# A change to a kernel

A Trainium2 kernel in raw Bass. Each change is traced through the code before it is run; then its result is given, and at the end why.

## The inputs

From the reference program:

~~~python
kernel_name = 'mk_xattn_ffn_d4_seqx_r8_2e6fd9'
~~~

The reference program's inputs, by name, type and shape:

~~~text
x: float32 [16, 128, 128]
ctx_1024: float32 [16, 128, 128]
mask_BxS2_bk0: bool [16, 128]
L0_xattn_wq: float32 [128, 128]
L0_xattn_bq: float32 [128]
L0_xattn_wk: float32 [128, 128]
L0_xattn_bk: float32 [128]
L0_xattn_wv: float32 [128, 128]
L0_xattn_bv: float32 [128]
L0_xattn_wo: float32 [128, 128]
L0_xattn_bo: float32 [128]
L0_ffn_w_r1: float32 [128, 32]
L0_ffn_b_r1: float32 [32]
L0_ffn_w_r2: float32 [32, 8]
L0_ffn_b_r2: float32 [8]
L0_ffn_w_h1: float32 [128, 32]
L0_ffn_b_h1: float32 [32]
L0_ffn_w_h2: float32 [32, 1]
L0_ffn_b_h2: float32 [1]
L0_ffn_expert_w1: float32 [8, 256, 64]
L0_ffn_expert_b1: float32 [8, 64]
L0_ffn_expert_w2: float32 [8, 64, 384]
L0_ffn_expert_b2: float32 [8, 384]
L0_ffn_w_s1: float32 [256, 64]
L0_ffn_b_s1: float32 [64]
L0_ffn_w_s2: float32 [64, 384]
L0_ffn_b_s2: float32 [384]
L0_ffn_shared_weight: float32 []
L0_ffn_w_f1: float32 [128, 256]
L0_ffn_b_f1: float32 [256]
L0_ffn_w_f2: float32 [256, 128]
L0_ffn_b_f2: float32 [128]
L0_ffn_integration_weight: float32 [128]
L0_ffn_mu: float32 [128]
L1_xattn_Wq: float32 [128, 128]
L1_xattn_bq: float32 [128]
L1_xattn_Wk: float32 [128, 128]
L1_xattn_bk: float32 [128]
L1_xattn_Wv: float32 [128, 128]
L1_xattn_bv: float32 [128]
L1_xattn_Wo: float32 [128, 128]
L1_xattn_bo: float32 [128]
L1_xattn_w1: float32 [64, 3]
L1_xattn_b1: float32 [64]
L1_xattn_w2: float32 [64, 64]
L1_xattn_b2: float32 [64]
L1_xattn_w3: float32 [1, 64]
L1_xattn_b3: float32 [1]
L1_ffn_router_w: float32 [128, 14]
L1_ffn_w1: float32 [14, 128, 256]
L1_ffn_b1: float32 [14, 256]
L1_ffn_w2: float32 [14, 256, 128]
L1_ffn_b2: float32 [14, 128]
L2_xattn_Wq1: float32 [128, 128]
L2_xattn_Wk1: float32 [128, 128]
L2_xattn_Wv1: float32 [128, 128]
L2_xattn_Wq2: float32 [128, 128]
L2_xattn_Wk2: float32 [128, 128]
L2_xattn_Wv2: float32 [128, 128]
L2_xattn_fc1_w: float32 [128, 128]
L2_xattn_fc1_b: float32 [128]
L2_xattn_fc2_w: float32 [128, 128]
L2_xattn_fc2_b: float32 [128]
L2_xattn_ln1_g: float32 [128]
L2_xattn_ln1_b: float32 [128]
L2_xattn_ln2_g: float32 [128]
L2_xattn_ln2_b: float32 [128]
L2_xattn_ln3_g: float32 [128]
L2_xattn_ln3_b: float32 [128]
L2_ffn_w_q: float32 [2048, 128]
L2_ffn_keys: float32 [8, 32, 2, 128]
L2_ffn_expert_down: float32 [1024, 128]
L2_ffn_expert_up: float32 [1024, 128]
L2_ffn_norm_w: float32 [128]
L3_xattn_Wq: float32 [128, 128]
L3_xattn_Wk: float32 [128, 128]
L3_xattn_Wv: float32 [128, 128]
L3_xattn_Wo: float32 [128, 128]
L3_xattn_bo: float32 [128]
L3_ffn_weight: float32 [128, 128]
L3_ffn_gate_w: float32 [8, 128]
L3_ffn_lora_U: float32 [8, 16, 128]
L3_ffn_lora_V: float32 [8, 128, 16]
~~~

## The kernel

This version passes the check below. Parts that the changes do not touch are left out, as marked.

~~~python
import concourse.bass as bass
from concourse import mybir
from contextlib import ExitStack, contextmanager
import math
F32 = mybir.dt.float32
BF16 = mybir.dt.bfloat16
U8 = mybir.dt.uint8
U32 = mybir.dt.uint32
ALU = mybir.AluOpType
ACT = mybir.ActivationFunctionType
AX = mybir.AxisListType
B, S, D = 16, 128, 128
NH, HD = 16, 8
P = 128
T = 2
# ... lines 16 to 26 left out
NCH = B * S // CH
@contextmanager
def cleared_semaphores(nc):
    taken = []
    def new_semaphore(name):
        taken.append(nc.alloc_semaphore(name=name))
# ... lines 33 to 38 left out
        self.place = {}
# ... lines 40 to 63 left out
class Chain:
    def __init__(self, eng, sem, per_pass):
        self.eng, self.sem, self.per_pass = eng, sem, per_pass
        self.i, self.n = 0, 0
    def begin(self, i):
        self.i, self.n = i, 0
    def __call__(self, ins):
        self.n += 1
        ins.then_inc(self.sem, 1)
        self.eng.wait_ge(self.sem, self.i * self.per_pass + self.n)
    def end(self):
        assert self.n == self.per_pass, (self.n, self.per_pass)
def layernorm(nc, m, tag, rms_gain=None):
    x, xnT, identity = m["x"], m["xnT"], m["identity"]
    with cleared_semaphores(nc) as new_semaphore, ExitStack() as ctx:
        def sb(name, shape):
            return ctx.enter_context(nc.sbuf_tensor(f"{tag}_{name}", shape, F32))
        def sem(name):
            return new_semaphore(f"{tag}_{name}")
# ... lines 83 to 90 left out
        pool_step = sem("pool_step")
# ... lines 92 to 153 left out
    x, xnT, ctxT, identity = m["x"], m["xnT"], m["ctxT"], m["identity"]
    PAIRS, KINDS, AHEAD = 2, 4, 5
    with cleared_semaphores(nc) as new_semaphore, ExitStack() as ctx:
        def sb(name, shape):
            return ctx.enter_context(nc.sbuf_tensor(f"{tag}_{name}", shape, F32))
        def ps(name, shape):
            return ctx.enter_context(nc.psum_tensor(f"{tag}_{name}", shape, F32))
        def sem(name):
            return new_semaphore(f"{tag}_{name}")
# ... lines 163 to 183 left out
        o_flipped, flat_stored, out_made, added = sem("o_flipped"), sem("flat_stored"), sem("out_made"), sem("added")
# ... lines 185 to 268 left out
            def flip(b):
                pe.wait_ge(max_taken, 2 * b + 2)
                if b >= 2:
                    pe.wait_ge(v_stored, b - 1)
                if b == 0:
                    pe.wait_ge(stored, KINDS)
                nc.tensor.transpose(side_ps[:, 0, :], neg_max[b % 2][:, :], identity[:, :]).then_inc(max_flipped, 1)
            def weigh(c):
                pe.wait_ge(past_kept if causal else exp_done, 2 * c + 2)
                pe.wait_ge(v_stored, c + 1)
                if c >= 2:
                    pe.wait_ge(added, c - 1)
                for t in range(T):
                    for j in range(J):
                        for g in range(G):
                            ins = mm(o_ps[c % 2][32 * g:32 * g + 32, t, :],
                                     v[c % 2][:, G * t + g, j:j + 2, :].rearrange("p a c -> p (a c)"),
                                     probs[c % 2][:, g, j, t, :], start=(j == 0), stop=(j == J - 1))
                ins.then_inc(pv_done, 1)
            def turn(c):
                pe.wait_ge(o_stored, c + 1)
                for t in range(T):
                    ins = nc.tensor.transpose(o_ps[c % 2][:, T + t, :], o[:, t, :], identity[:, :])
                ins.then_inc(o_turned, 1)
# ... lines 293 to 301 left out
            def project_out(c):
                pe.wait_ge(flat_stored, c + 1)
                mm(o_ps[c % 2][:, 1, :], o_flat[:, :], w["wo"][:, :], start=True, stop=True).then_inc(out_made, 1)
# ... lines 305 to 400 left out
            def add(c):
                dve.wait_ge(bo_added, c // 4 + 1)
                dve.wait_ge(out_made, c + 1)
                V.tensor_tensor(x[:, c, :], x[:, c, :], o_ps[c % 2][:, 1, :], ALU.add).then_inc(added, 1)
# ... lines 405 to 421 left out
        def sb(name, shape):
            m[name] = ctx.enter_context(nc.sbuf_tensor(f"{tag}_{name}", shape, F32))
# ... lines 424 to 434 left out
    x, xnT, ctxT, identity = m["x"], m["xnT"], m["ctxT"], m["identity"]
# ... lines 436 to 438 left out
        def sb(name, shape):
            return ctx.enter_context(nc.sbuf_tensor(f"{tag}_{name}", shape, F32))
        def ps(name, shape):
            return ctx.enter_context(nc.psum_tensor(f"{tag}_{name}", shape, F32))
        def sem(name):
            return new_semaphore(f"{tag}_{name}")
# ... lines 445 to 447 left out
        sums = sb("sums", [P, S])
# ... lines 449 to 455 left out
        summed, sums_stored, sums_turned, sums_kept = sem("summed"), sem("sums_stored"), sem("sums_turned"), sem("sums_kept")
# ... lines 457 to 523 left out
            def flip(b):
                pe.wait_ge(max_taken, 2 * b + 2)
                if b:
                    pe.wait_ge(q_shifted, b)
                else:
                    pe.wait_ge(stored, KINDS)
                nc.tensor.transpose(side_ps[:, 0, :], neg_max[b % 2][:, :], identity[:, :]).then_inc(max_flipped, 1)
# ... lines 531 to 541 left out
            def turn(c):
                pe.wait_ge(sums_stored, c + 1)
                nc.tensor.transpose(sums_ps[c % 2][:, 1, :], sums[:, :], identity[:, :]).then_inc(sums_turned, 1)
# ... lines 545 to 627 left out
        def sb(name, shape):
            return ctx.enter_context(nc.sbuf_tensor(f"{tag}_{name}", shape, F32))
        def ps(name, shape):
            return ctx.enter_context(nc.psum_tensor(f"{tag}_{name}", shape, F32))
# ... lines 632 to 637 left out
        own = sb("own", [P, B, T, HT])
# ... lines 639 to 642 left out
        sums_made, means_made = new_semaphore(f"{tag}_sums_made"), new_semaphore(f"{tag}_means_made")
# ... lines 644 to 707 left out
def attend_tempered(nc, m, w, tag, meanwhile):
    x, ctxT, identity, q_all, k_heads = m["x"], m["ctxT"], m["identity"], m["q_all"], m["k_heads"]
    with cleared_semaphores(nc) as new_semaphore, ExitStack() as ctx:
        def sb(name, shape):
            return ctx.enter_context(nc.sbuf_tensor(f"{tag}_{name}", shape, F32))
        def ps(name, shape):
            return ctx.enter_context(nc.psum_tensor(f"{tag}_{name}", shape, F32))
        def sem(name):
            return new_semaphore(f"{tag}_{name}")
# ... lines 717 to 724 left out
        scored, exp_done = sem("scored"), sem("exp_done")
        v_projected, v_stored, pv_done, o_stored = sem("v_projected"), sem("v_stored"), sem("pv_done"), sem("o_stored")
        o_turned, step, o_scaled = sem("o_turned"), sem("step"), sem("o_scaled")
        o_flipped, flat_stored, out_made, added = sem("o_flipped"), sem("flat_stored"), sem("out_made"), sem("added")
# ... lines 729 to 777 left out
            def turn(c):
                pe.wait_ge(o_stored, c + 1)
                for t in range(T):
                    ins = nc.tensor.transpose(o_ps[c % 2][:, T + t, :], o[:, t, :], identity[:, :])
                ins.then_inc(o_turned, 1)
# ... lines 783 to 786 left out
            def project_out(c):
                pe.wait_ge(flat_stored, c + 1)
                mm(o_ps[c % 2][:, 1, :], o_flat[:, :], w["wo"][:, :], start=True, stop=True).then_inc(out_made, 1)
# ... lines 790 to 852 left out
            def add(c):
                dve.wait_ge(bo_added, c // 4 + 1)
                dve.wait_ge(out_made, c + 1)
                V.tensor_tensor(x[:, c, :], x[:, c, :], o_ps[c % 2][:, 1, :], ALU.add).then_inc(added, 1)
# ... lines 857 to 870 left out
def refine_experts(nc, m, w, tag, meanwhile):
    E, HID, PAIRS, PARTS, ITERS, DT = 8, 64, 4, 3, 2, 0.1
# ... lines 873 to 875 left out
    x, xnT, identity = m["x"], m["xnT"], m["identity"]
    layernorm(nc, m, tag + "_ln")
    with cleared_semaphores(nc) as new_semaphore, ExitStack() as ctx:
        def sb(name, shape, dt=F32):
            return ctx.enter_context(nc.sbuf_tensor(f"{tag}_{name}", shape, dt))
        def sem(name):
            return new_semaphore(f"{tag}_{name}")
        def ps(name):
            return ctx.enter_context(nc.psum_tensor(f"{tag}_{name}", [P, CH], F32))
        route = sb("route", [33, CH])
        logits = sb("logits", [P, 4, E])
        best = sb("best", [P, 4, 8])
# ... lines 888 to 903 left out
        soft, push, keep = sb("soft", [P, CH]), sb("push", [P, CH]), sb("keep", [P, CH])
        moved = sb("moved", [P, CH])
        v_new, move, part = sb("v_new", [P, CH]), sb("move", [P, CH]), sb("part", [P, CH])
# ... lines 907 to 933 left out
        act_step, dve_step = sem("act_step"), sem("dve_step")
# ... lines 935 to 953 left out
        def _(pe):
            def mm(out, lhs, rhs, start=True, stop=True):
                return nc.tensor.matmul(out, lhs, rhs, start=start, stop=stop)
            def hide(i, it, layers, features):
                for n in range(0, len(layers), 2):
                    both = layers[n:n + 2]
# ... lines 960 to 1114 left out
        def _(dve):
# ... lines 1116 to 1133 left out
            with dve.Fori(0, NCH) as i:
# ... lines 1135 to 1236 left out
                xs = x[:, bass.ds(i * 4, 4), :]
# ... lines 1238 to 1240 left out
def top1_experts(nc, m, w, tag, meanwhile):
    E, FT = 14, 2
    NT = E * FT
    RING = 4
    x, xnT, identity = m["x"], m["xnT"], m["identity"]
    layernorm(nc, m, tag + "_ln")
    with cleared_semaphores(nc) as new_semaphore, ExitStack() as ctx:
        def sb(name, shape, dt=F32):
            return ctx.enter_context(nc.sbuf_tensor(f"{tag}_{name}", shape, dt))
        def sem(name):
            return new_semaphore(f"{tag}_{name}")
        def ps(name):
            return ctx.enter_context(nc.psum_tensor(f"{tag}_{name}", [P, CH], F32))
# ... lines 1254 to 1258 left out
        best, best_at, at = sb("best", [P, 4, 8]), sb("best_at", [P, 4, 8], U32), sb("at", [P, 4])
# ... lines 1260 to 1273 left out
        dve_step, act_step = sem("dve_step"), sem("act_step")
# ... lines 1275 to 1282 left out
        def _(pe):
# ... lines 1284 to 1288 left out
            with pe.Fori(0, NCH) as i:
# ... lines 1290 to 1295 left out
                def first(n):
# ... lines 1297 to 1306 left out
                def second(n):
# ... lines 1308 to 1334 left out
        def _(act):
            A = nc.scalar
# ... lines 1337 to 1357 left out
        def _(dve):
# ... lines 1359 to 1362 left out
            with dve.Fori(0, NCH) as i:
# ... lines 1364 to 1393 left out
                for q in range(4):
                    xb = x[:, i * 4 + q, :]
# ... lines 1396 to 1399 left out
def gated_lora(nc, m, w, tag, meanwhile):
    E, R = 8, 16
    x, xnT, identity = m["x"], m["xnT"], m["identity"]
    layernorm(nc, m, tag + "_ln")
    with cleared_semaphores(nc) as new_semaphore, ExitStack() as ctx:
        def sb(name, shape):
            return ctx.enter_context(nc.sbuf_tensor(f"{tag}_{name}", shape, F32))
        def ps(name, shape):
            return ctx.enter_context(nc.psum_tensor(f"{tag}_{name}_ps", shape, F32))
# ... lines 1409 to 1413 left out
        flip_ps, out_ps = ps("flip", [P, 4, S]), [ps(f"out{k}", [P, 4, S]) for k in range(2)]
        gated, projected, below_made, exps_made, step = \
            [new_semaphore(f"{tag}_{n}") for n in ("gated", "projected", "below_made", "exps_made", "step")]
        low_made, flipped, flip_stored, out_made, added = \
            [new_semaphore(f"{tag}_{n}") for n in ("low_made", "flipped", "flip_stored", "out_made", "added")]
# ... lines 1419 to 1423 left out
        def _(pe):
# ... lines 1425 to 1432 left out
            for i in range(NCH):
# ... lines 1434 to 1440 left out
                if i >= 2:
                    pe.wait_ge(added, i - 1)
# ... lines 1443 to 1447 left out
                ins.then_inc(out_made, 1)
        @block.scalar
        def _(act):
            act.wait_ge(below_made, 1)
            nc.scalar.activation(exps[:, :, :], below[:, :, :], ACT.Exp).then_inc(exps_made, 1)
            for i in range(NCH):
                act.wait_ge(flipped, i + 1)
                nc.scalar.copy(low_t[i][:, :, :], flip_ps[:, :, :]).then_inc(flip_stored, 1)
        @block.vector
        def _(dve):
            V = nc.vector
            chain = Chain(dve, step, 0)
            def add(i):
                dve.wait_ge(out_made, i + 1)
                xs = x[:, 4 * i:4 * i + 4, :]
                V.tensor_tensor(xs, xs, out_ps[i % 2][:, :, :], ALU.add).then_inc(added, 1)
# ... lines 1464 to 1467 left out
            V.tensor_tensor(below[:, :, :], gate_ps[:, :, 0:E], each_gate(neg_top), ALU.add).then_inc(below_made, 1)
# ... lines 1469 to 1472 left out
            for i in range(NCH):
                dve.wait_ge(projected, i + 1)
                V.tensor_tensor(low[i].rearrange("p q e r -> p (q e) r"),
                                low_ps[i].rearrange("p q (e r) -> p (q e) r", r=R),
                                gate[:, 4 * i:4 * i + 4, :].rearrange("p q e -> p (q e)").unsqueeze(2)
                                .broadcast_to([P, 4 * E, R]), ALU.mult).then_inc(low_made, 1)
# ... lines 1479 to 1482 left out
def two_attentions(nc, m, w, tag, meanwhile):
    x, xnT, ctxT, identity = m["x"], m["xnT"], m["ctxT"], m["identity"]
    layernorm(nc, m, tag + "_ln")
    with cleared_semaphores(nc) as new_semaphore, ExitStack() as ctx:
# ... lines 1487 to 1492 left out
        def stream(n):
            st = Stream()
            def sb(name, shape):
                return ctx.enter_context(nc.sbuf_tensor(f"{tag}_{name}{n}_sb", shape, F32))
            def sem(name):
                return new_semaphore(f"{tag}_{name}{n}")
# ... lines 1499 to 1509 left out
            st.hid = sb("hid", Q4)
# ... lines 1511 to 1515 left out
            st.stage_made, st.dve_step = sem("stage_made"), sem("dve_step")
# ... lines 1517 to 1532 left out
        def _(pe):
            def each(st, name, i, products):
                st.banks.wait_free(pe, name, i)
                for out, lhs, rhs in products:
                    ins = nc.tensor.matmul(out, lhs, rhs, start=True, stop=True)
                st.banks.fill(ins, name)
            def flip(st, name, i, source):
                st.banks.wait_free(pe, name, i)
                for q in range(4):
                    ins = nc.tensor.transpose(st.banks.bank(name)[:, q, :], source[:, q, :], identity[:, :])
                st.banks.fill(ins, name)
# ... lines 1544 to 1551 left out
            for st in streams:
                for s in st.banks.freed:
                    pe.sem_inc(s, 1)
            with pe.Fori(0, PASSES) as i:
# ... lines 1556 to 1558 left out
                for a in range(2):
# ... lines 1560 to 1573 left out
                    for st in streams:
                        st.banks.wait_freed(pe, f"flip{a}", i)
# ... lines 1576 to 1584 left out
                for st in streams:
                    st.banks.wait_freed(pe, "hid", i)
                    each(st, "fc", i, [(st.banks.bank("fc")[:, q, :], st.hid[:, q, :], w["fc2_w"][:, :]) for q in range(4)])
        @block.scalar
        def _(act):
            A = nc.scalar
# ... lines 1591 to 1593 left out
            with act.Fori(0, PASSES) as i:
                for st in streams:
                    A.copy(st.xc[:, :, :], xnT[:, bass.ds(i * 8 + st.first, 4), :])
                    A.copy(st.ctx_c[:, :, :], ctxT[:, bass.ds(i * 8 + st.first, 4), :]).then_inc(st.inputs_set, 1)
# ... lines 1598 to 1613 left out
                for st in streams:
                    st.banks.wait_filled(act, "hid", i)
# ... lines 1616 to 1618 left out
        def _(dve):
# ... lines 1620 to 1622 left out
            def wide(row):
                return row[:, :].unsqueeze(1).broadcast_to(Q4)
            def norm(st, i, n, out):
# ... lines 1626 to 1642 left out
                V.tensor_tensor(out[:, :, :], z[:, :, :], wide(w[f"ln{n + 1}_b"]), ALU.add).then_inc(st.stage_made, 1)
                dve.wait_ge(st.stage_made, i * 3 + n + 1)
            def steps(st, i):
# ... lines 1646 to 1686 left out
                chain(V.tensor_tensor(z[:, :, :], y[:, :, :], wide(w["fc2_b"]), ALU.add))
                yield from norm(st, i, 2, y)
                xs = x[:, bass.ds(i * 8 + st.first, 4), :]
                chain(V.tensor_tensor(xs, xs, y[:, :, :], ALU.add))
                chain.end()
            with dve.Fori(0, PASSES) as i:
                turns = [steps(st, i) for st in streams]
# ... lines 1694 to 1897 stand in the diff
    return np.ascontiguousarray(bits.astype(np.uint16)).view(np.float32)
def _layout(a):
    import numpy as np
    f = np.float32
    out = {}
    p = np.arange(P)
    out["identity"] = np.eye(P, dtype=f)
    out["ident_bf"] = bf16(np.eye(P))
    neg = np.where(p[None, :] > p[:, None], NEG, 0.0)
    out["future_bf"] = bf16(np.broadcast_to(neg[:, None], (P, 4, P)))
    out["past_bf"] = bf16(np.broadcast_to(neg.T[:, None], (P, 4, P)))
# ... lines 1909 to 1918 left out
    def heads(w):
# ... lines 1920 to 1945 left out
    out["l1_bkj"] = np.where(parity[:, :, None] > 0, out["l1_bk"][:, None, :], 0).reshape(P, J * T)
    out["l3_bk"] = np.where(parity[:, :, None] > 0, out["l3_bk"][:, None, :], 0).reshape(P, J * T)
    full = MASKED / SCORE_SCALE
    of_max, of_mask = (p % 16 >= ROW_MAX) & (p % 16 < ROW_MASK), p % 16 == ROW_MASK
    out["l0_mask_mult"] = np.where(parity > 0, np.where(of_max, 0, np.where(of_mask, full, 1))[:, None], 0).astype(f)
    out["l0_mask_add"] = np.where(parity > 0, np.where(of_max, 1, np.where(of_mask, -full, 0))[:, None], 0).astype(f)
    out["l1_w1"] = a["L1_xattn_w1"].T
    out["l1_b1"] = a["L1_xattn_b1"][:, None]
    out["l1_w2"] = np.concatenate([a["L1_xattn_w2"].T, np.zeros((64, 64), f)], axis=1)
    out["l1_b2"] = a["L1_xattn_b2"][:, None]
    out["l1_w3"] = np.broadcast_to(a["L1_xattn_w3"].T, (64, P))
# ... lines 1957 to 1963 stand in the diff
    return tag if tag in GROUPS else "common"
def pack(arrays):
    import numpy as np
    packed, where, width = {}, {}, {}
    for name, v in arrays.items():
        if v.dtype != np.float32 or name in ALONE:
            packed[name] = np.ascontiguousarray(v)
            continue
        g = group_of(name)
        flat = np.zeros((P, v[0].size), np.float32)
        flat[:v.shape[0]] = v.reshape(v.shape[0], -1)
        where[name] = (g, width.get(g, 0), v.shape)
        width[g] = width.get(g, 0) + flat.shape[1]
        packed.setdefault(g, []).append(flat)
    return {n: np.concatenate(v, axis=1) if isinstance(v, list) else v for n, v in packed.items()}, where
def _layout_ffn(a, out):
# ... lines 1980 to 1983 left out
    E = 8
# ... lines 1985 to 1987 left out
    rows = np.arange(4)[:, None] * 2 + p[None, :] // 64
# ... lines 1989 to 2029 left out
    out["l3f_down"] = a["L3_ffn_lora_U"].reshape(P, P).T
    out["l3f_up"] = a["L3_ffn_lora_V"].transpose(0, 2, 1).reshape(P, P)
    out["iota128"] = np.broadcast_to(np.arange(P, dtype=f), (P, P))
    out["future_f32"] = np.where(p[None, :] > p[:, None], NEG, 0.0).astype(f)
    for n in ("Wq1", "Wk1", "Wv1", "Wq2", "Wk2", "Wv2", "fc1_w", "fc2_w"):
        out["l2_" + n] = a["L2_xattn_" + n]
    out["l2_fc1_b"] = a["L2_xattn_fc1_b"][:, None]
    for n in ("fc2_b", "ln1_g", "ln1_b", "ln2_g", "ln2_b", "ln3_g", "ln3_b"):
        out["l2_" + n] = np.broadcast_to(a["L2_xattn_" + n], (P, P))
# ... lines 2039 to 2048 stand in the diff
        for n, d in dram.items():
            if n in IN_PLACE_OF:
                continue
            shape = list(d.shape)
            for late, early in IN_PLACE_OF.items():
                if n == early:
                    shape[1] = max(shape[1], dram[late].shape[1])
            group[n] = ctx.enter_context(nc.sbuf_tensor(n + "_in", shape, d.dtype))
        for late, early in IN_PLACE_OF.items():
            group[late] = group[early]
        for n, d in dram.items():
            loaded[n] = ctx.enter_context(nc.semaphore(n + "_loaded"))
            if n not in GROUPS and n != "common":
                m[n] = group[n]
        by_group = {g: {} for g in GROUPS + ("common",)}
        for name, (g, first, shape) in where.items():
            size = 1
            for s in shape[1:]:
                size *= s
            ap = group[g][0:shape[0], first:first + size]
            if name.endswith("_bf"):
                ap, shape = ap.bitcast(BF16), shape[:-1] + (2 * shape[-1],)
            if len(shape) > 2:
                axes = "abcd"[:len(shape) - 1]
                ap = ap.rearrange(f"p ({' '.join(axes)}) -> p {' '.join(axes)}", **dict(zip(axes, shape[1:])))
            if g == "common":
# ... lines 2075 to 2080 stand in the diff
            for n in names:
                index = (slice(None), slice(0, dram[n].shape[1])) + tuple(slice(None) for _ in dram[n].shape[2:])
                partitions = slice(0, dram[n].shape[0])
                sp.dma_start(group[n][(partitions,) + index[1:]], dram[n]).then_inc(loaded[n], 16)
        def wait(sp, *names):
            for n in names:
                sp.wait_ge(loaded[n], 16)
        with nc.Block() as block:
            @block.sync
            def _(sp):
                load(sp, "x", "common", "l0", "ctxT", *[n for n in m if n in dram and n not in ALONE])
                wait(sp, "x", "common")
                wait(sp, "l0", "ctxT", *[n for n in m if n in dram and n not in ALONE])
                load(sp, "l0f", "l1", "l1f", "l2", "l3f")
        run = [
            ("l0_xattn", cross_attention, "l0", dict(masked_keys=True), lambda sp: wait(sp, "l0f")),
# ... lines 2097 to 2103 stand in the diff
        ]
        if layers != LAYERS:
            first = [r[2] for r in run if r[0] == layers[0]][0]
            with nc.Block() as block:
                @block.sync
                def _(sp):
                    if first in IN_PLACE_OF:
                        wait(sp, IN_PLACE_OF[first])
                        load(sp, first)
                    wait(sp, first)
# ... lines 2114 to 2116 left out
        with nc.Block() as block:
            @block.sync
            def _(sp):
                sp.dma_start(out, m["x"][:, :, :]).then_inc(stored, 16)
                sp.wait_ge(stored, 16)
def kernel(**inputs):
# ... lines 2123 to 2127 left out
    dram = {n: nc.dram_tensor(f"in_{n}", list(v.shape), mybir.dt.from_np(v.dtype), kind="ExternalInput").ap()
# ... lines 2129 to 2133 left out
~~~

## The check

Each version is built for the chip and then run in the instruction-level simulator with its race detector on. The run must end, and the outputs must be finite and agree with the reference within bounds. A version can fail by a data race, a semaphore race, a deadlock, NaN or inf, wrong values, a read of memory that it has not written, or a refusal by the build. The simulator fills memory that was never written with NaN and refuses most reads of bytes that still belong to an earlier tile.

## Change 1, to the kernel above

~~~diff
--- before.py
+++ after.py
@@ -1694,204 +1694,317 @@
                 while turns:
                     turns = [t for t in turns if next(t, "ended") != "ended"]
 def product_keys(nc, m, w, tag, meanwhile):
-    H, K, DK = 8, 32, 128
-    E = K * K
-    ET = E // P
+    H, K, GB, TERMS = 8, 32, 4, 4
+    KK = K // GB
+    FAR = 1.0e30
     x, xnT, identity = m["x"], m["xnT"], m["identity"]
     layernorm(nc, m, tag + "_ln", rms_gain=w["norm_w"])
     with cleared_semaphores(nc) as new_semaphore, ExitStack() as ctx:
-        def sb(name, shape, dt=F32):
-            return ctx.enter_context(nc.sbuf_tensor(f"{tag}_{name}_sb", shape, dt))
+        def sb(name, shape):
+            return ctx.enter_context(nc.sbuf_tensor(f"{tag}_{name}_sb", shape, F32))
         def sem(name):
             return new_semaphore(f"{tag}_{name}")
         def ps(name, shape):
             return ctx.enter_context(nc.psum_tensor(f"{tag}_{name}", shape, F32))
-        RING = 4
-        fold = sb("fold", [P, H, 2, K])
-        xb = sb("xb", [P, S])
-        sim = [sb(f"sim{r}", [P, H, 2, K]) for r in range(2)]
-        top = sb("top", [P, H, 2, 8])
-        pairs = sb("pairs", [P, H, 8, 8])
-        best = sb("best", [P, H, 8])
-        least = [sb(f"least{r}", [P, H]) for r in range(2)]
-        sums = [sb(f"sums{k}", [P, K, K]) for k in range(RING)]
-        kept = [sb(f"kept{k}", [P, E]) for k in range(RING)]
-        hid, given = sb("hid", [P, ET, S]), sb("given", [P, ET, S])
-        sim_ps, hid_ps, given_ps, out_ps = ps("sim_ps", [P, 512]), ps("hid_ps", [P, ET, S]), ps("given_ps", [P, ET, S]), \
-            ps("out_ps", [P, 512])
-        fold_made, fold_stored, xb_set, scored, sim_stored, sums_made, kept_made, kept_flipped = [
-            sem(n) for n in ("fold_made", "fold_stored", "xb_set", "scored", "sim_stored", "sums_made", "kept_made",
-                             "kept_flipped")]
-        hid_made, hid_stored, given_made, out_made, added, least_made = [
-            sem(n) for n in ("hid_made", "hid_stored", "given_made", "out_made", "added", "least_made")]
-        dve_step = sem("dve_step")
+        spare, taken = m["spare"], [0]
+        def carve(shape):
+            axes = "abcd"[:len(shape)]
+            size = math.prod(shape)
+            part = spare[:, taken[0]:taken[0] + size]
+            taken[0] += size
+            return part.rearrange(f"p ({' '.join(axes)}) -> p {' '.join(axes)}", **dict(zip(axes, shape)))
+        factors = sb("factors", [P, 2, GB, H, TERMS * K])
+        left_t, right_t = sb("left_t", [P, K, S]), sb("right_t", [P, K, S])
+        hid = sb("hid", [P, K, GB, K])
+        fold = carve([H, 2, K])
+        above = carve([2, H, 2 * K])
+        others = [carve([H, K]) for r in range(2)]
+        second_sim = [sb(f"second_sim{r}", [P, H, K]) for r in range(2)]
+        top = [carve([H, 2, 8]) for r in range(2)]
+        pairs, best, least = carve([H, 28]), carve([H, 8]), [carve([H, 1]) for r in range(2)]
+        out_t = carve([GB, S])
+        sim_ps = [ps(f"sim_ps{r}", [P, H, 2, K]) for r in range(2)]
+        turn_ps = [ps(f"turn_ps{r}", [P, 4, S]) for r in range(2)]
+        given_ps = ps("given_ps", [P, 4, 512])
+        fold_stored, sim_made, parts_made, factors_made = [
+            sem(n) for n in ("fold_stored", "sim_made", "parts_made", "factors_made")]
+        turn_filled, turn_freed = [sem(f"turn_filled{k}") for k in range(2)], [sem(f"turn_freed{k}") for k in range(2)]
+        factors_stored, hid_stored, given_made, weighted = [
+            sem(n) for n in ("factors_stored", "hid_stored", "given_made", "weighted")]
+        half_stored, sums_made, above_made = [sem(n) for n in ("half_stored", "sums_made", "above_made")]
+        out_made, out_stored, dve_step, pool_step = [sem(n) for n in ("out_made", "out_stored", "dve_step", "pool_step")]
+        uses = [("fold", 0, 0)] + [("hid", 0, c) for c in range(KK)]
+        for g in range(NCH):
+            uses += [("left", g, c) for c in range(KK)] + [("right", g, c) for c in range(KK)]
+            if g:
+                uses += [("out", g - 1, 0)] + [("hid", g, c) for c in range(KK)]
+        uses += [("out", NCH - 1, 0)]
+        place = {use: n for n, use in enumerate(uses)}
         block = ctx.enter_context(nc.Block())
+        def both(q, left, right, width):
+            whole = factors[:, :, :, :, :]
+            size = GB * H * TERMS * K
+            return bass.AP(whole.tensor, whole.offset + q * H * TERMS * K + left,
+                           [[2 * size, P], [size + right - left, 2], [TERMS * K, H], [1, width]])
+        def turn_bank(use):
+            return turn_ps[place[use] % 2]
+        def wait_turn_free(pe, use):
+            n = place[use]
+            if n >= 2:
+                pe.wait_ge(turn_freed[n % 2], n // 2)
+        def turn_fill(ins, use):
+            ins.then_inc(turn_filled[place[use] % 2], 1)
+        def wait_turn_filled(eng, use):
+            n = place[use]
+            eng.wait_ge(turn_filled[n % 2], n // 2 + 1)
+        def turn_free(ins, use):
+            ins.then_inc(turn_freed[place[use] % 2], 1)
         @block.sync
         def _(sp):
             meanwhile(sp)
         @block.tensor
         def _(pe):
             mm = nc.tensor.matmul
+            def score(b):
+                if b == 0:
+                    pe.wait_ge(fold_stored, 1)
+                if b >= 2:
+                    pe.wait_ge(parts_made, b - 1)
+                mm(sim_ps[b % 2][:, :, :, :], xnT[:, b, :], fold[:, :, :, :], start=True, stop=True).then_inc(sim_made, 1)
+            def hide(g):
+                for c in range(KK):
+                    use = ("hid", g, c)
+                    wait_turn_free(pe, use)
+                    for k in range(4):
+                        for q in range(4):
+                            rows = slice(K * q, K * q + K)
+                            ins = mm(turn_bank(use)[rows, k, :], w["down"][:, 4 * c + k, :],
+                                     xnT[:, GB * g:GB * g + GB, rows], start=True, stop=True)
+                    turn_fill(ins, use)
+            def turn(g):
+                pe.wait_ge(factors_made, GB * g + GB)
+                for side, name in enumerate(("left", "right")):
+                    for c in range(KK):
+                        use = (name, g, c)
+                        wait_turn_free(pe, use)
+                        for k in range(4):
+                            source = factors[:, side].rearrange("p g h (f k) -> p (g h f) k", k=K)[:, :, 4 * c + k]
+                            ins = nc.tensor.transpose(turn_bank(use)[:, k, :], source, identity[:, :])
+                        turn_fill(ins, use)
+            def give(g, q):
+                n = GB * g + q
+                if q == 0:
+                    pe.wait_ge(factors_stored, 2 * KK * (g + 1))
+                    if g:
+                        pe.wait_ge(out_stored, g)
+                if q >= 2:
+                    pe.wait_ge(weighted, n - 1)
+                rows = slice(K * q, K * q + K)
+                given = given_ps[:, 2 * (q % 2):2 * (q % 2) + 2, :].rearrange("p a (t k) -> p (a t) k", k=K)
+                for t in range(K):
+                    for u in range(4):
+                        token = K * u + t
+                        ins = mm(given[K * u:K * u + K, t, :], left_t[rows, :, token], right_t[rows, :, token],
+                                 start=True, stop=True)
+                ins.then_inc(given_made, 1)
+            def project_out(g):
+                pe.wait_ge(weighted, GB * g + GB)
+                for k in range(K):
+                    for u in range(4):
+                        rows = slice(K * u, K * u + K)
+                        ins = mm(given_ps[:, u, 0:S], w["up"][rows, k, :], hid[rows, k, :, :],
+                                 start=(k == 0), stop=(k == K - 1))
+                ins.then_inc(out_made, 1)
+            def finish(g):
+                use = ("out", g, 0)
+                pe.wait_ge(out_stored, g + 1)
+                wait_turn_free(pe, use)
+                for q in range(GB):
+                    ins = nc.tensor.transpose(turn_bank(use)[:, q, :], out_t[:, q, :], identity[:, :])
+                turn_fill(ins, use)
             for h in range(H):
                 for j in range(2):
-                    ins = mm(sim_ps[:, (2 * h + j) * K:(2 * h + j) * K + K], w["w_q"][:, 2 * h + j, :],
-                             w["keys"][:, 2 * h + j, :], start=True, stop=True)
-            ins.then_inc(fold_made, 1)
-            pe.wait_ge(fold_stored, 1)
-            pe.sem_inc(kept_flipped, RING)
-            pe.sem_inc(added, 1)
-            def score(b):
-                pe.wait_ge(xb_set, b + 1)
-                pe.wait_ge(sim_stored, b)
-                mm(sim_ps[:, :], xb[:, :], fold[:, :, :, :], start=True, stop=True).then_inc(scored, 1)
-            def hide(b):
-                for e in range(ET):
-                    ins = mm(hid_ps[:, e, :], w["down"][:, e, :], xnT[:, b, :], start=True, stop=True)
-                ins.then_inc(hid_made, 1)
-            def flip(b, h):
-                pe.wait_ge(kept_made, b * H + h + 1 + RING)
-                for e in range(ET):
-                    ins = mm(given_ps[:, e, :], kept[h % RING][:, P * e:P * e + P], identity[:, :],
-                             start=(h == 0 and e % 4 == 0), stop=(h == H - 1), skip_group_check=True)
-                ins.then_inc(kept_flipped, 1)
-            def batch(b, last=False):
-                for h in range(H):
-                    flip(b, h)
-                    if h == 0 and not last:
-                        score(b + 1)
-                if not last:
-                    pe.wait_ge(hid_stored, b + 1)
-                    hide(b + 1)
-                pe.wait_ge(given_made, b + 1)
-                pe.wait_ge(added, b + 1)
-                for e in range(ET):
-                    ins = mm(out_ps[:, 0:D], given[:, e, :], w["up"][:, e, :], start=(e == 0), stop=(e == ET - 1))
-                ins.then_inc(out_made, 1)
-            pe.wait_ge(xb_set, 1)
-            mm(sim_ps[:, :], xb[:, :], fold[:, :, :, :], start=True, stop=True).then_inc(scored, 1)
+                    ins = mm(turn_bank(("fold", 0, 0)).rearrange("p a s -> p (a s)")[:, (2 * h + j) * K:(2 * h + j) * K + K],
+                             w["w_q"][:, 2 * h + j, :], w["keys"][:, 2 * h + j, :], start=True, stop=True)
+            turn_fill(ins, ("fold", 0, 0))
+            score(0)
+            score(1)
             hide(0)
-            with pe.Fori(0, B - 1) as b:
-                batch(b)
-            batch(B - 1, last=True)
+            score(2)
+            score(3)
+            for g in range(NCH):
+                if g < NCH - 1:
+                    score(GB * g + 4)
+                    score(GB * g + 5)
+                turn(g)
+                if g:
+                    finish(g - 1)
+                    hide(g)
+                give(g, 0)
+                if g < NCH - 1:
+                    score(GB * g + 6)
+                give(g, 1)
+                if g < NCH - 1:
+                    score(GB * g + 7)
+                give(g, 2)
+                give(g, 3)
+                project_out(g)
+            finish(NCH - 1)
         @block.scalar
         def _(act):
             A = nc.scalar
-            def gelu(b, first=False):
-                act.wait_ge(hid_made, b + 1)
-                if not first:
-                    act.wait_ge(given_made, b)
-                for k in range(2):
-                    ins = A.activation(hid[:, 4 * k:4 * k + 4, :], hid_ps[:, 4 * k:4 * k + 4, :], ACT.Gelu)
-                ins.then_inc(hid_stored, 1)
-            A.copy(xb[:, :], xnT[:, 0, :]).then_inc(xb_set, 1)
-            act.wait_ge(fold_made, 1)
-            A.copy(fold[:, :, :, :].rearrange("p h j k -> p (h j k)"), sim_ps[:, :]).then_inc(fold_stored, 1)
-            def store_scores(b, r):
-                act.wait_ge(scored, b + 1)
-                A.copy(sim[r][:, :, :, :].rearrange("p h j k -> p (h j k)"), sim_ps[:, :]).then_inc(sim_stored, 1)
-            def prepare(b, r):
-                act.wait_ge(scored, b)
-                A.copy(xb[:, :], xnT[:, b, :]).then_inc(xb_set, 1)
-                store_scores(b, r)
-                gelu(b)
-            store_scores(0, 0)
-            gelu(0, first=True)
-            with act.Fori(0, B // 2 - 1) as i:
-                for r in (1, 0):
-                    prepare(i * 2 + (1 if r else 2), r)
-            prepare(B - 1, 1)
+            def gelu(g):
+                for c in range(KK):
+                    use = ("hid", g, c)
+                    wait_turn_filled(act, use)
+                    act_out = hid[:, 4 * c:4 * c + 4, :, :].rearrange("p k g t -> p k (g t)")
+                    turn_free(A.activation(act_out, turn_bank(use)[:, :, :], ACT.Gelu), use)
+                act.wait_ge(turn_freed[place[("hid", g, KK - 1)] % 2], place[("hid", g, KK - 1)] // 2 + 1)
+                act.wait_ge(turn_freed[place[("hid", g, KK - 2)] % 2], place[("hid", g, KK - 2)] // 2 + 1)
+                act.sem_inc(hid_stored, 1)
+            def store_factors(g):
+                for name, out in (("left", left_t), ("right", right_t)):
+                    for c in range(KK):
+                        use = (name, g, c)
+                        wait_turn_filled(act, use)
+                        turn_free(A.copy(out[:, 4 * c:4 * c + 4, :], turn_bank(use)[:, :, :]), use)
+                for c in (KK - 2, KK - 1):
+                    n = place[("right", g, c)]
+                    act.wait_ge(turn_freed[n % 2], n // 2 + 1)
+                act.sem_inc(factors_stored, 2 * KK)
+            def store_half(b):
+                act.wait_ge(sim_made, b + 1)
+                if b >= 2:
+                    act.wait_ge(sums_made, b - 1)
+                A.copy(second_sim[b % 2][:, :, :], sim_ps[b % 2][:, :, 1, :]).then_inc(half_stored, 1)
+            def store_out(g):
+                act.wait_ge(out_made, g + 1)
+                if g:
+                    act.wait_ge(turn_filled[place[("out", g - 1, 0)] % 2], place[("out", g - 1, 0)] // 2 + 1)
+                A.copy(out_t.rearrange("p g (u t) -> p u g t", u=4),
+                       given_ps[:, :, 0:S].rearrange("p u (g t) -> p u g t", g=GB)).then_inc(out_stored, 1)
+            use = ("fold", 0, 0)
+            wait_turn_filled(act, use)
+            turn_free(A.copy(fold.rearrange("p h j k -> p (h j k)"), turn_bank(use).rearrange("p a s -> p (a s)")), use)
+            act.wait_ge(turn_freed[0], 1)
+            act.sem_inc(fold_stored, 1)
+            store_half(0)
+            store_half(1)
+            gelu(0)
+            store_half(2)
+            store_half(3)
+            for g in range(NCH):
+                more = g < NCH - 1
+                if more:
+                    store_half(GB * g + 4)
+                    store_half(GB * g + 5)
+                store_factors(g)
+                if g:
+                    gelu(g)
+                if more:
+                    store_half(GB * g + 6)
+                    store_half(GB * g + 7)
+                store_out(g)
         @block.gpsimd
         def _(pool):
-            pool.sem_inc(sums_made, RING)
-            with pool.Fori(0, B // 2) as i:
-                for r in range(2):
-                    b = i * 2 + r
-                    for h in range(H):
-                        if h == 0:
-                            pool.wait_ge(sim_stored, b + 1)
-                        pool.wait_ge(kept_made, b * H + h + 1)
-                        nc.gpsimd.tensor_tensor(sums[h % RING][:, :, :],
-                                                sim[r][:, h, 0, :].unsqueeze(2).broadcast_to([P, K, K]),
-                                                sim[r][:, h, 1, :].unsqueeze(1).broadcast_to([P, K, K]), ALU.add) \
-                            .then_inc(sums_made, 1)
+            TT = nc.gpsimd.tensor_tensor
+            own = Chain(pool, pool_step, 0)
+            def wide(a):
+                return a.unsqueeze(2).broadcast_to([P, H, 2, K])
+            def each(a):
+                return a.unsqueeze(3).broadcast_to([P, H, 2, K])
+            for b in range(B):
+                r, q = b % 2, b % GB
+                summed, hot, second = both(q, 2 * K, 0, 2 * K), both(q, 0, 2 * K, K), both(q, K, 3 * K, K)
+                pool.wait_ge(parts_made, b + 1)
+                TT(factors[:, 1, q, :, 0:2 * K].rearrange("p h (f k) -> p h f k", k=K),
+                   wide(second_sim[r][:, :, :]), each(top[r][:, :, 0, 0:2]), ALU.add)
+                TT(factors[:, 0, q, :, 2 * K:4 * K].rearrange("p h (f k) -> p h f k", k=K),
+                   wide(others[r][:, :, :]), each(top[r][:, :, 1, 0:2]), ALU.add).then_inc(sums_made, 1)
+                own(TT(second, second, hot, ALU.subtract))
+                pool.wait_ge(above_made, b + 1)
+                TT(summed, summed, above[:, :, :, :], ALU.mult).then_inc(factors_made, 1)
         @block.vector
         def _(dve):
             V = nc.vector
-            chain = Chain(dve, dve_step, 4)
-            LEAD = 3
-            dve.sem_inc(kept_made, RING)
-            def await_scores(b, r):
-                dve.wait_ge(sim_stored, b + 1)
-                V.memset(least[r][:, :], 0.0)
-            def halves_best(r, heads):
-                for h in heads:
+            own = Chain(dve, dve_step, 0)
+            def tops(b):
+                r = b % 2
+                dve.wait_ge(half_stored, b + 1)
+                if b >= 2:
+                    dve.wait_ge(factors_made, b - 1)
+                for h in range(H):
                     for j in range(2):
-                        ins = V.max(top[:, h, j, :], sim[r][:, h, j, :])
-                return ins
-            def pair_sums():
-                return V.tensor_tensor(pairs[:, :, :, :], top[:, :, 0, :].unsqueeze(3).broadcast_to([P, H, 8, 8]),
-                                       top[:, :, 1, :].unsqueeze(2).broadcast_to([P, H, 8, 8]), ALU.add)
-            def pairs_best(r):
-                V.memset(least[r][:, :], 0.0)
+                        ins = V.max(top[r][:, h, j, :], sim_ps[r][:, h, j, :])
+                own(ins)
+            def threshold(b):
+                r = b % 2
+                V.tensor_tensor(pairs[:, :, 0:16].rearrange("p h (a c) -> p h a c", a=2),
+                                top[r][:, :, 0, 0:2].unsqueeze(3).broadcast_to([P, H, 2, 8]),
+                                top[r][:, :, 1, :].unsqueeze(2).broadcast_to([P, H, 2, 8]), ALU.add)
+                own(V.tensor_tensor(pairs[:, :, 16:28].rearrange("p h (a c) -> p h a c", a=6),
+                                    top[r][:, :, 0, 2:8].unsqueeze(3).broadcast_to([P, H, 6, 2]),
+                                    top[r][:, :, 1, 0:2].unsqueeze(2).broadcast_to([P, H, 6, 2]), ALU.add))
                 for h in range(H):
-                    ins = V.max(best[:, h, :], pairs[:, h, :, :])
-                return ins
-            def threshold(r):
-                return V.tensor_scalar(least[r][:, :], best[:, :, 7], 0.0, None, ALU.max)
-            def keep(b, r, h):
-                k = h % RING
-                dve.wait_ge(sums_made, b * H + h + 1 + RING)
-                dve.wait_ge(kept_flipped, b * H + h + 1)
-                flat = sums[k][:, :, :].rearrange("p a c -> p (a c)")
-                V.scalar_tensor_tensor(kept[k][:, :], flat, least[r][:, h:h + 1], flat, ALU.is_ge, ALU.mult) \
-                    .then_inc(kept_made, 1)
-            def give(b):
-                dve.wait_ge(hid_stored, b + 1)
-                dve.wait_ge(kept_flipped, b * H + H + RING)
-                for k in range(2):
-                    s = slice(4 * k, 4 * k + 4)
-                    ins = V.tensor_tensor(given[:, s, :], hid[:, s, :], given_ps[:, s, :], ALU.mult)
-                ins.then_inc(given_made, 1)
-            def add(b):
-                dve.wait_ge(out_made, b + 1)
-                V.tensor_tensor(x[:, b, :], x[:, b, :], out_ps[:, 0:D], ALU.add).then_inc(added, 1)
-            def batch(b, r):
-                await_scores(b + 1, 1 - r)
-                ins = halves_best(1 - r, range(H))
-                ins.then_inc(dve_step, 1)
-                keep(b, r, 3)
-                dve.wait_ge(dve_step, (b + 1) * 4 + 1)
-                pair_sums().then_inc(dve_step, 1)
-                keep(b, r, 4)
-                dve.wait_ge(dve_step, (b + 1) * 4 + 2)
-                pairs_best(1 - r).then_inc(dve_step, 1)
-                keep(b, r, 5)
-                dve.wait_ge(dve_step, (b + 1) * 4 + 3)
-                threshold(1 - r).then_inc(dve_step, 1)
-                for h in range(6, H):
-                    keep(b, r, h)
-                give(b)
-                dve.wait_ge(dve_step, (b + 1) * 4 + 4)
-                for h in range(LEAD):
-                    keep(b + 1, 1 - r, h)
-                add(b)
-            await_scores(0, 0)
-            chain.begin(0)
-            chain(halves_best(0, range(H)))
-            chain(pair_sums())
-            chain(pairs_best(0))
-            chain(threshold(0))
-            chain.end()
-            for h in range(LEAD):
-                keep(0, 0, h)
-            with dve.Fori(0, B // 2 - 1) as i:
-                for r in range(2):
-                    batch(i * 2 + r, r)
-            batch(B - 2, 0)
-            for h in range(LEAD, H):
-                keep(B - 1, 1, h)
-            give(B - 1)
-            add(B - 1)
+                    ins = V.max(best[:, h, :], pairs[:, h, :])
+                own(ins)
+                V.tensor_scalar(least[r][:, :, :], best[:, :, 7:8], 0.0, None, ALU.max)
+            def parts(b):
+                g, r = b // GB, b % 2
+                sim = sim_ps[r]
+                left, right = factors[:, 0, b % GB], factors[:, 1, b % GB]
+                if g:
+                    wait_turn_filled(dve, ("right", g - 1, KK - 1))
+                def wide(a):
+                    return a.unsqueeze(2).broadcast_to([P, H, 2, K])
+                def each(a):
+                    return a.unsqueeze(3).broadcast_to([P, H, 2, K])
+                for j, hot in ((1, right[:, :, 2 * K:4 * K]), (0, left[:, :, 0:2 * K])):
+                    ins = V.tensor_tensor(hot.rearrange("p h (f k) -> p h f k", k=K),
+                                          wide(sim[:, :, j, :]), each(top[r][:, :, j, 0:2]), ALU.is_ge)
+                own(ins)
+                V.scalar_tensor_tensor(others[r][:, :, :], left[:, :, K:2 * K], -FAR, sim[:, :, 0, :], ALU.mult, ALU.add) \
+                    .then_inc(parts_made, 1)
+            def compare(b):
+                dve.wait_ge(sums_made, b + 1)
+                if b:
+                    dve.wait_ge(factors_made, b)
+                V.tensor_tensor(above[:, :, :, :], both(b % GB, 2 * K, 0, 2 * K),
+                                least[b % 2][:, :, :].unsqueeze(1).broadcast_to([P, 2, H, 2 * K]), ALU.is_ge) \
+                    .then_inc(above_made, 1)
+            def weigh(g, q):
+                dve.wait_ge(hid_stored, g + 1)
+                dve.wait_ge(given_made, GB * g + q + 1)
+                given = given_ps[:, 2 * (q % 2):2 * (q % 2) + 2, :].rearrange("p a (t k) -> p k (a t)", k=K)
+                V.tensor_tensor(hid[:, :, q, :], hid[:, :, q, :], given, ALU.mult).then_inc(weighted, 1)
+            def add(g):
+                use = ("out", g, 0)
+                wait_turn_filled(dve, use)
+                xs = x[:, GB * g:GB * g + GB, :]
+                turn_free(V.tensor_tensor(xs, xs, turn_bank(use)[:, :, :], ALU.add), use)
+            for g in range(NCH):
+                for q in range(GB):
+                    b = GB * g + q
+                    tops(b)
+                    if b:
+                        compare(b - 1)
+                    if g and q == 2:
+                        weigh(g - 1, 0)
+                    if g and q == 3:
+                        weigh(g - 1, 3)
+                    threshold(b)
+                    if g >= 2 and q == 0:
+                        add(g - 2)
+                    if g and q == 2:
+                        weigh(g - 1, 1)
+                    parts(b)
+                    if g and q == 2:
+                        weigh(g - 1, 2)
+            compare(B - 1)
+            add(NCH - 2)
+            for q in range(GB):
+                weigh(NCH - 1, q)
+            add(NCH - 1)
 def bf16(constant):
     import numpy as np
     bits = np.ascontiguousarray(constant, np.float32).view(np.uint32) >> 16
@@ -1957,7 +2070,7 @@
     out["l1_b3"] = np.broadcast_to(a["L1_xattn_b3"][None], (P, 1))
     _layout_ffn(a, out)
     return pack(out)
-GROUPS = ("l0", "l0f", "l1", "l1f", "l2", "l2f", "l3", "l3f")
+GROUPS = ("l0", "l0f", "l1", "l1f", "l2", "l2f", "l2u", "l3", "l3f")
 ALONE = ("x", "ctxT")
 def group_of(name):
     tag = name.split("_")[0]
@@ -2039,10 +2152,10 @@
     out["l2f_norm_w"] = a["L2_ffn_norm_w"][:, None]
     out["l2f_w_q"] = a["L2_ffn_w_q"].reshape(16, P, P).transpose(1, 0, 2)
     out["l2f_keys"] = a["L2_ffn_keys"].transpose(3, 0, 2, 1).reshape(P, 16, 32)
-    out["l2f_down"] = a["L2_ffn_expert_down"].T.reshape(P, 8, P)
-    out["l2f_up"] = a["L2_ffn_expert_up"].reshape(8, P, P).transpose(1, 0, 2)
+    out["l2f_down"] = a["L2_ffn_expert_down"].T.reshape(P, 32, 32).transpose(0, 2, 1)
+    out["l2u_up"] = np.tile(a["L2_ffn_expert_up"].reshape(32, 32, P), (4, 1, 1))
 LAYERS = ("l0_xattn", "l0_ffn", "l1_xattn", "l1_ffn", "l2_xattn", "l2_ffn", "l3_xattn", "l3_ffn")
-IN_PLACE_OF = {"l2f": "l0f", "l3": "l0"}
+IN_PLACE_OF = {"l2f": "l0f", "l2u": "l1f", "l3": "l0"}
 def build(nc, dram, where, out, layers=LAYERS):
     with ExitStack() as ctx:
         m, group, loaded = {}, {}, {}
@@ -2075,6 +2188,8 @@
                 m[name] = ap
             else:
                 by_group[g][name[len(g) + 1:]] = ap
+        by_group["l2f"].update(by_group["l2u"])
+        m["spare"] = group["l1f"][:, dram["l2u"].shape[1]:]
         m["xnT"] = ctx.enter_context(nc.sbuf_tensor("xnT", [P, B, S], F32))
         stored = ctx.enter_context(nc.semaphore("stored"))
         def load(sp, *names):
@@ -2097,7 +2212,7 @@
             ("l0_ffn", refine_experts, "l0f", {}, lambda sp: (load(sp, "l3"), wait(sp, "l1"))),
             ("l1_xattn", tempered_attention, "l1", {}, lambda sp: (load(sp, "l2f"), wait(sp, "l1f"))),
             ("l1_ffn", top1_experts, "l1f", {}, lambda sp: wait(sp, "l2")),
-            ("l2_xattn", two_attentions, "l2", {}, lambda sp: wait(sp, "l2f")),
+            ("l2_xattn", two_attentions, "l2", {}, lambda sp: (load(sp, "l2u"), wait(sp, "l2f", "l2u"))),
             ("l2_ffn", product_keys, "l2f", {}, lambda sp: wait(sp, "l3")),
             ("l3_xattn", cross_attention, "l3", dict(causal=True), lambda sp: wait(sp, "l3f")),
             ("l3_ffn", gated_lora, "l3f", {}, lambda sp: None),
~~~

### Trace

1. Hunks in diff order.
   - `product_keys` is rewritten. It has new SBUF tensors `factors`, `left_t`, `right_t`, `hid`, `second_sim`. Small buffers are carved from `m["spare"]`. PSUM is `sim_ps` x2, `turn_ps` x2, `given_ps`. New semaphores come with all-unrolled loops on four engines.
   - `GROUPS` gains `l2u`.
   - `l2f_down` becomes [P, c, a]; `l2u_up` is tiled four times, [128, 32, 128].
   - `IN_PLACE_OF` puts `l2u` in `l1f`.
   - `build` merges `up` into `l2f` and defines `spare`.
   - `l2_xattn`'s meanwhile loads `l2u` and waits for it.

2. Space. PSUM: `sim_ps` 8·2·32 = 512 fp32, one bank each; `turn_ps` one bank each; `given_ps` four. That is 2+2+4 = 8 banks. SBUF: `factors` 8192 floats (32 KiB), `left_t`, `right_t`, `hid` 16 KiB each, `second_sim` 2 KiB: 82 KiB, replacing about 50 KiB. The whole total cannot be formed. The carves take 512+1024+512+256+224+64+16+512 = 3120 floats after column 4096, so `l1f` must be 7216 wide. Its layout is left out; 14 experts with two 28·128 weights would give 7168 before router and biases. This stays an unproved margin.

3. Does the `l2u` DMA overwrite live bytes? `l1f` serves `top1_experts`, whose block ends before `l2_xattn` starts, and `wait(sp, "l2f", "l2u")` stands in `l2_xattn`'s own block. `by_group["l2f"].update(by_group["l2u"])` supplies `w["up"]` under that name. The bytes are there before `product_keys`.

4. Arithmetic. The pair list covers 2·8 + 6·2 = 28 sums. A pair with ranks (i+1)(j+1) above 8 cannot be in the top 8, so rows 0–1 with all columns and rows 2–7 with columns 0–1 suffice. A kept pair has a left rank below 2 or a right rank below 2. Terms 0,1 take left hot rows times gated sums. Terms 2,3 take right hot rows times `others`, where the left top two are pushed to -1e30 and then multiplied by 0. No pair is counted twice. `second - hot` turns a two-hot mask into the second one-hot, after `others` has read the two-hot copy. The gate is `>= max(best8, 0)`, as before.

5. `both(q, 2K, 0, 2K)`: offset q·1024+64, side step 4096-64, head step 128, width 64; the second side begins at 4096+q·1024. The partition step 8192 is exactly the row 2·4·8·128. The pattern is in bounds, and only dim 0 steps partitions.

6. Layouts. Transposed `factors` has partition g·32+h·4+f, so `left_t[rows]` at quadrant q is batch q's 32 terms. `give` writes [32u+a, t, c]. `hide` with `down[:, c, a]` writes hid[32u+a, c, batch, t]. `weigh` views `given` as [p, k, t], matching `hid[:, :, q, :]`. `up` at partition 32u+a, column c is expert 32a+c. `project_out` yields [d, u, (g t)], and `store_out` reorders it to [d, g, (u t)]. Values agree.

7. Do row tiles collide in a PSUM bank? `give(g,q)` uses only row tile q, with four column tiles on disjoint partitions; q and q+1 use banks {0,1} and {2,3}. `give(g,2)` waits `weighted` 4g+1. `project_out` uses row tile u on bank u alone, after `weighted` 4g+4. The Trainium skill's PSUM page warns against two row tiles in one bank and against a second `first_mm` in an open group; here each bank has one open group. Start partitions 0/32/64/96 are the tile positions its TensorE page lists.

8. `turn_ps`. Uses: fold 0, hid0 1–8, left0 9–16, right0 17–24, left1 25–32, right1 33–40, out0 41, hid1 42–49, and so on. PE issues in that order. Use n waits for n//2 frees of its bank, so frees by ACT and DVE are strictly serial. The ACT self-waits before `sem_inc(hid_stored)` and `sem_inc(factors_stored, 16)` cover the last use of each bank, and no other increment can reach those values first.

9. Deadlock question: `hide(1)` c=1 (use 43) needs out0 freed, but `add(0)` sits in DVE group 2. Before it DVE needs `tops(8)`. `score(8)` precedes `turn(1)` on PE and `store_half(8)` precedes `store_factors(1)` on ACT, so neither lies behind `hide(1)`. Then `compare(7)` lets Pool raise `factors_made` to 8, `turn(1)` runs, and `finish(0)` fills. The circle is open.

10. The same for `weigh(0,0)`, at b=6: it needs `tops(6)`; `score(6)` follows `give(0,0)` and waits `parts_made` 5, given at b=4. `score(7)` waits 6, from b=5, before `give(0,2)`. DVE weighs 0,1,2 at b=6 and 3 at b=7, matching `weighted` counts 1 to 4. At the end `compare(15)`, `turn(3)`, `finish(2)`, `add(2)`, `hide(3)`, then gives and weighs, then `finish(3)`: each is met.

11. Reuse hazards.
    - `second_sim`: `store_half` waits `sums_made` b-1.
    - `top`, `others`: `tops` waits `factors_made` b-1.
    - `above`: `compare` waits `factors_made` b.
    - `sim_ps`: `score` waits `parts_made` b-1, which follows ACT's read through `half_stored`.
    - `factors`: `parts` in group g waits the fill of right (g-1,7); MATMULs complete in program order.
    - `left_t`, `hid`: ACT rewrites them only after `store_out(g-1)` waited `out_made`.
    - `out_t`: `store_out` waits the fill of out g-1.

12. Unsignalled writes. `least[r]` has no increment, yet `parts` waits `own` on later DVE instructions before `compare(b)`. Pool's first sum has none, but `sums_made` fires on the next Pool instruction when all eight cores finish, each core working in order. The multiply waits `above_made`; the subtract touches other columns than `compare` reads. Pool reads only SBUF; each DVE operation has at most one PSUM input. These hold.

13. Forecast. No certain fault appears. The riskiest new access is the overwrite of `factors` by `parts` while transposes may still read, closed by `wait_turn_filled(dve, ("right", g - 1, KK - 1))`. What remains is the unseen width of `l1f` and total SBUF, which would be a build refusal. A pass is expected.

Verdict before the run: it passes the check (chance of passing: 76 in 100).

### Result

The version passed the check. It also gave the right result on a Trainium2 chip.

## Why change 1 passed

A near version failed with a data race:

~~~text
RaceCondition: Single-core race (core 0)
WRITE(l2f_factors_sb) without proper synchronization with prior op READ(l2f_factors_sb) which is PE instruction #3573, but this WRITE is only synchronized with PE instructions through #3572.
Prior Instruction I-8332 :  PE Matmult wait:S[l2f_turn_freed1]>=11 out=[dt.float32@l2f_turn_ps1_set:[[512, 128], [1, 128]]] in=[dt.float32@common_in_set:[[3135, 128], [1, 128]], dt.float32@l2f_factors_sb_set+4120:[[8192, 128], [32, 128]]] start_tensor_calc=True stop_tensor_calc=True is_transpose=True tile_size=(128, 128) tile_position=(0, 0) 
[cut]
~~~

From that version to this one:

~~~diff
--- before.py
+++ after.py
@@ -1727,6 +1727,6 @@
         turn_ps = [ps(f"turn_ps{r}", [P, 4, S]) for r in range(2)]
         given_ps = ps("given_ps", [P, 4, 512])
-        fold_stored, sim_made, parts_made, factors_made, factors_turned = [
-            sem(n) for n in ("fold_stored", "sim_made", "parts_made", "factors_made", "factors_turned")]
+        fold_stored, sim_made, parts_made, factors_made = [
+            sem(n) for n in ("fold_stored", "sim_made", "parts_made", "factors_made")]
         turn_filled, turn_freed = [sem(f"turn_filled{k}") for k in range(2)], [sem(f"turn_freed{k}") for k in range(2)]
         factors_stored, hid_stored, given_made, weighted = [
@@ -1792,5 +1792,4 @@
                             ins = nc.tensor.transpose(turn_bank(use)[:, k, :], source, identity[:, :])
                         turn_fill(ins, use)
-                pe.sem_inc(factors_turned, 1)
             def give(g, q):
                 n = GB * g + q
@@ -1956,5 +1955,5 @@
                 left, right = factors[:, 0, b % GB], factors[:, 1, b % GB]
                 if g:
-                    dve.wait_ge(factors_turned, g)
+                    wait_turn_filled(dve, ("right", g - 1, KK - 1))
                 def wide(a):
                     return a.unsqueeze(2).broadcast_to([P, H, 2, K])
~~~

The easiest place to break is the single `factors` buffer. In a later group `parts` overwrites it on VectorE, while PE transposes of the previous group may still be reading it. `wait_turn_filled(dve, ("right", g - 1, KK - 1))` closes this, because `turn_fill` attaches that increment to the last transpose. The Trainium skill's PSUM page gives the rule: an increment on an engine instruction fires at its completion, a sequencer-only one does not wait for completion.

The near version used `pe.sem_inc(factors_turned, 1)` after the transposes and `dve.wait_ge(factors_turned, g)`. Its message names `S[l2f_turn_freed1]>=11` and offset 4120 = 4096 + 24, which is right, c = 6, k = 0, group 0 (use 23, bank 1, 23 // 2 = 11). By the code, c = 7 (use 24) waits for 12 frees of bank 0, the last of them of use 22, c = 5. So the standalone increment proves only chunks through c = 5, which fits "only synchronized with PE instructions through #3572"; that #3572 is the last transpose of c = 5 is likely. Chunks 6 and 7 were uncovered.

The trace in hindsight. The forecast was right. Step 11 decided it: it names the wait on the fill of right (g-1, 7) and the order in which MATMULs complete. It does not contrast this with a standalone PE increment, which is what the near run exposes. The recount agrees: 3120 carved floats, eight PSUM banks, uses 41 for out0 and 42 to 49 for hid1, and 21 frees of bank 1 before use 43. Step 2's doubt about the `l1f` width and total SBUF rested on left-out lines and a guess at 7168; the build settles both. The deadlock questions of steps 9 and 10 are settled by the run as well.

To carry over. When a buffer read by PE transposes is overwritten by another engine, check that the wait meets an increment attached to the last transpose or to a later PE matmul or transpose, not a trailing `pe.sem_inc` with no covering wait or drain before it, and count which earlier chunks the bank-free waits already prove complete.
